# Retimed event schedule: rounds for the embedding-duo transposes, first-tile placement of the late duos, and rounds of the interleaved top MLP

A Trainium2 kernel in raw Bass, reviewed for correctness before it was run.

## The reference

~~~python
import numpy as np
import jax
import jax.numpy as jnp
def _softmax(x, axis=-1):
    return jax.nn.softmax(x, axis=axis)
def _gelu(x):
    return jax.nn.gelu(x, approximate=True)
def _silu(x):
    return jax.nn.silu(x)
def _sigmoid(x):
    return jax.nn.sigmoid(x)
def _layernorm(x, axis=-1, eps=1e-05):
    m = jnp.mean(x, axis=axis, keepdims=True)
    v = jnp.var(x, axis=axis, keepdims=True)
    return (x - m) / jnp.sqrt(v + eps)
def _scatter_add(tgt, idx, src, axis=0):
    return tgt.at[idx].add(src)
def _segment_sum(src, seg, n):
    return jax.ops.segment_sum(src, seg, n)
kernel_name = 'mk_dlrm_tower_d1_rec_r8_a99a77'
def setup_inputs(seed: int=0):
    np.random.seed(seed)
    _w = jnp.asarray
    def _rec_inputs():
        import jax
        import jax.numpy as jnp
        _tk = jax.random.key(seed)
        dense_ctx = jax.random.normal(jax.random.fold_in(_tk, 190), (2048, 16), jnp.float32)
        ids = jnp.stack([jax.random.randint(jax.random.fold_in(_tk, 200 + f), (2048,), 0, v, jnp.int32) for f, v in enumerate([125000, 1000, 1000, 1000, 12500, 1250, 12500, 1250, 1250, 1000, 1000, 125000, 12500, 125000, 12500, 1000, 1000, 12500, 12500, 12500, 1250, 12500, 1000, 1000, 1250, 1000, 1000, 1000, 1250, 1250, 1250, 1000])], axis=1)
        tbl_0 = 0.05 * jax.random.normal(jax.random.fold_in(_tk, 500 + 0), (125000, 64), jnp.float32)
        tbl_1 = 0.05 * jax.random.normal(jax.random.fold_in(_tk, 500 + 1), (1000, 64), jnp.float32)
        tbl_2 = 0.05 * jax.random.normal(jax.random.fold_in(_tk, 500 + 2), (1000, 64), jnp.float32)
        tbl_3 = 0.05 * jax.random.normal(jax.random.fold_in(_tk, 500 + 3), (1000, 64), jnp.float32)
        tbl_4 = 0.05 * jax.random.normal(jax.random.fold_in(_tk, 500 + 4), (12500, 64), jnp.float32)
        tbl_5 = 0.05 * jax.random.normal(jax.random.fold_in(_tk, 500 + 5), (1250, 64), jnp.float32)
        tbl_6 = 0.05 * jax.random.normal(jax.random.fold_in(_tk, 500 + 6), (12500, 64), jnp.float32)
        tbl_7 = 0.05 * jax.random.normal(jax.random.fold_in(_tk, 500 + 7), (1250, 64), jnp.float32)
        tbl_8 = 0.05 * jax.random.normal(jax.random.fold_in(_tk, 500 + 8), (1250, 64), jnp.float32)
        tbl_9 = 0.05 * jax.random.normal(jax.random.fold_in(_tk, 500 + 9), (1000, 64), jnp.float32)
        tbl_10 = 0.05 * jax.random.normal(jax.random.fold_in(_tk, 500 + 10), (1000, 64), jnp.float32)
        tbl_11 = 0.05 * jax.random.normal(jax.random.fold_in(_tk, 500 + 11), (125000, 64), jnp.float32)
        tbl_12 = 0.05 * jax.random.normal(jax.random.fold_in(_tk, 500 + 12), (12500, 64), jnp.float32)
        tbl_13 = 0.05 * jax.random.normal(jax.random.fold_in(_tk, 500 + 13), (125000, 64), jnp.float32)
        tbl_14 = 0.05 * jax.random.normal(jax.random.fold_in(_tk, 500 + 14), (12500, 64), jnp.float32)
        tbl_15 = 0.05 * jax.random.normal(jax.random.fold_in(_tk, 500 + 15), (1000, 64), jnp.float32)
        tbl_16 = 0.05 * jax.random.normal(jax.random.fold_in(_tk, 500 + 16), (1000, 64), jnp.float32)
        tbl_17 = 0.05 * jax.random.normal(jax.random.fold_in(_tk, 500 + 17), (12500, 64), jnp.float32)
        tbl_18 = 0.05 * jax.random.normal(jax.random.fold_in(_tk, 500 + 18), (12500, 64), jnp.float32)
        tbl_19 = 0.05 * jax.random.normal(jax.random.fold_in(_tk, 500 + 19), (12500, 64), jnp.float32)
        tbl_20 = 0.05 * jax.random.normal(jax.random.fold_in(_tk, 500 + 20), (1250, 64), jnp.float32)
        tbl_21 = 0.05 * jax.random.normal(jax.random.fold_in(_tk, 500 + 21), (12500, 64), jnp.float32)
        tbl_22 = 0.05 * jax.random.normal(jax.random.fold_in(_tk, 500 + 22), (1000, 64), jnp.float32)
        tbl_23 = 0.05 * jax.random.normal(jax.random.fold_in(_tk, 500 + 23), (1000, 64), jnp.float32)
        tbl_24 = 0.05 * jax.random.normal(jax.random.fold_in(_tk, 500 + 24), (1250, 64), jnp.float32)
        tbl_25 = 0.05 * jax.random.normal(jax.random.fold_in(_tk, 500 + 25), (1000, 64), jnp.float32)
        tbl_26 = 0.05 * jax.random.normal(jax.random.fold_in(_tk, 500 + 26), (1000, 64), jnp.float32)
        tbl_27 = 0.05 * jax.random.normal(jax.random.fold_in(_tk, 500 + 27), (1000, 64), jnp.float32)
        tbl_28 = 0.05 * jax.random.normal(jax.random.fold_in(_tk, 500 + 28), (1250, 64), jnp.float32)
        tbl_29 = 0.05 * jax.random.normal(jax.random.fold_in(_tk, 500 + 29), (1250, 64), jnp.float32)
        tbl_30 = 0.05 * jax.random.normal(jax.random.fold_in(_tk, 500 + 30), (1250, 64), jnp.float32)
        tbl_31 = 0.05 * jax.random.normal(jax.random.fold_in(_tk, 500 + 31), (1000, 64), jnp.float32)
        _rk = jax.random.fold_in(_tk, 7)
        W_top1 = 0.0441942 * jax.random.normal(jax.random.fold_in(_tk, 801), (512, 512), jnp.float32)
        W_top2 = 0.0441942 * jax.random.normal(jax.random.fold_in(_tk, 802), (512, 256), jnp.float32)
        W_top3 = 0.0625 * jax.random.normal(jax.random.fold_in(_tk, 803), (256, 1), jnp.float32)
        b_top1 = jnp.zeros((512,), jnp.float32)
        b_top2 = jnp.zeros((256,), jnp.float32)
        return (dense_ctx, ids, tbl_0, tbl_1, tbl_2, tbl_3, tbl_4, tbl_5, tbl_6, tbl_7, tbl_8, tbl_9, tbl_10, tbl_11, tbl_12, tbl_13, tbl_14, tbl_15, tbl_16, tbl_17, tbl_18, tbl_19, tbl_20, tbl_21, tbl_22, tbl_23, tbl_24, tbl_25, tbl_26, tbl_27, tbl_28, tbl_29, tbl_30, tbl_31, W_top1, b_top1, W_top2, b_top2, W_top3)
    dense_ctx, ids, tbl_0, tbl_1, tbl_2, tbl_3, tbl_4, tbl_5, tbl_6, tbl_7, tbl_8, tbl_9, tbl_10, tbl_11, tbl_12, tbl_13, tbl_14, tbl_15, tbl_16, tbl_17, tbl_18, tbl_19, tbl_20, tbl_21, tbl_22, tbl_23, tbl_24, tbl_25, tbl_26, tbl_27, tbl_28, tbl_29, tbl_30, tbl_31, W_top1, b_top1, W_top2, b_top2, W_top3 = _rec_inputs()
    def _L0_rec_setup():
        import jax, jax.numpy as jnp
        import numpy as np
        FIELDS = 32
        EMBED = 64
        BATCH = 1024
        PAIR = FIELDS * (FIELDS - 1) // 2
        def _pair_ids(fields):
            pairs = np.array([(i, j) for i in range(fields - 1) for j in range(i + 1, fields)], dtype=np.int32)
            return (jnp.asarray(pairs[:, 0]), jnp.asarray(pairs[:, 1]))
        key = jax.random.key(seed)
        k1, k2 = jax.random.split(key)
        inputs = jax.random.normal(k1, (BATCH, FIELDS, EMBED), dtype=jnp.float32)
        w = 0.05 * jax.random.normal(k2, (PAIR, EMBED, EMBED), dtype=jnp.float32)
        return {'inputs': inputs, 'w': w}
    _L0_rec_all = _L0_rec_setup()
    _L0_rec_in = {k: v for k, v in _L0_rec_all.items() if k in ('w',)}
    del _L0_rec_all
    return {'dense_ctx': dense_ctx, 'ids': ids, 'tbl_0': tbl_0, 'tbl_1': tbl_1, 'tbl_2': tbl_2, 'tbl_3': tbl_3, 'tbl_4': tbl_4, 'tbl_5': tbl_5, 'tbl_6': tbl_6, 'tbl_7': tbl_7, 'tbl_8': tbl_8, 'tbl_9': tbl_9, 'tbl_10': tbl_10, 'tbl_11': tbl_11, 'tbl_12': tbl_12, 'tbl_13': tbl_13, 'tbl_14': tbl_14, 'tbl_15': tbl_15, 'tbl_16': tbl_16, 'tbl_17': tbl_17, 'tbl_18': tbl_18, 'tbl_19': tbl_19, 'tbl_20': tbl_20, 'tbl_21': tbl_21, 'tbl_22': tbl_22, 'tbl_23': tbl_23, 'tbl_24': tbl_24, 'tbl_25': tbl_25, 'tbl_26': tbl_26, 'tbl_27': tbl_27, 'tbl_28': tbl_28, 'tbl_29': tbl_29, 'tbl_30': tbl_30, 'tbl_31': tbl_31, 'W_top1': W_top1, 'b_top1': b_top1, 'W_top2': W_top2, 'b_top2': b_top2, 'W_top3': W_top3, 'L0_rec_w': _L0_rec_in['w']}
def reference(dense_ctx, ids, tbl_0, tbl_1, tbl_2, tbl_3, tbl_4, tbl_5, tbl_6, tbl_7, tbl_8, tbl_9, tbl_10, tbl_11, tbl_12, tbl_13, tbl_14, tbl_15, tbl_16, tbl_17, tbl_18, tbl_19, tbl_20, tbl_21, tbl_22, tbl_23, tbl_24, tbl_25, tbl_26, tbl_27, tbl_28, tbl_29, tbl_30, tbl_31, W_top1, b_top1, W_top2, b_top2, W_top3, L0_rec_w):
    import jax
    import jax.numpy as jnp
    def _L0_rec_ref(inputs, w):
        import jax, jax.numpy as jnp
        import numpy as np
        FIELDS = 32
        EMBED = 64
        BATCH = 1024
        PAIR = FIELDS * (FIELDS - 1) // 2
        def _pair_ids(fields):
            pairs = np.array([(i, j) for i in range(fields - 1) for j in range(i + 1, fields)], dtype=np.int32)
            return (jnp.asarray(pairs[:, 0]), jnp.asarray(pairs[:, 1]))
        ids_x, ids_y = _pair_ids(FIELDS)
        p = inputs[:, ids_x, :]
        q = inputs[:, ids_y, :]
        pw = jnp.einsum('bpi,pij->bpj', p, w)
        out = jnp.einsum('bpj,bpj->bp', pw, q)
        return out
    e = jnp.stack([tbl_0[ids[:, 0]], tbl_1[ids[:, 1]], tbl_2[ids[:, 2]], tbl_3[ids[:, 3]], tbl_4[ids[:, 4]], tbl_5[ids[:, 5]], tbl_6[ids[:, 6]], tbl_7[ids[:, 7]], tbl_8[ids[:, 8]], tbl_9[ids[:, 9]], tbl_10[ids[:, 10]], tbl_11[ids[:, 11]], tbl_12[ids[:, 12]], tbl_13[ids[:, 13]], tbl_14[ids[:, 14]], tbl_15[ids[:, 15]], tbl_16[ids[:, 16]], tbl_17[ids[:, 17]], tbl_18[ids[:, 18]], tbl_19[ids[:, 19]], tbl_20[ids[:, 20]], tbl_21[ids[:, 21]], tbl_22[ids[:, 22]], tbl_23[ids[:, 23]], tbl_24[ids[:, 24]], tbl_25[ids[:, 25]], tbl_26[ids[:, 26]], tbl_27[ids[:, 27]], tbl_28[ids[:, 28]], tbl_29[ids[:, 29]], tbl_30[ids[:, 30]], tbl_31[ids[:, 31]]], axis=1)
    z = _L0_rec_ref(e, L0_rec_w)
    z = z.reshape(z.shape[0], -1)
    h = jnp.concatenate([z, dense_ctx], axis=1)
    h = jnp.maximum(h @ W_top1 + b_top1, 0.0)
    h = jnp.maximum(h @ W_top2 + b_top2, 0.0)
    y = h @ W_top3
    return y
_drawn_inputs = setup_inputs
def setup_inputs(seed=0):
    import zlib
    import numpy as np
    out = dict(_drawn_inputs(seed))
    spreads = {'b_top1': (0.0, 0.1), 'b_top2': (0.0, 0.1)}
    factors = {'tbl_0': 6.305,
     'tbl_1': 5.962,
     'tbl_2': 5.844,
     'tbl_3': 5.538,
     'tbl_4': 4.872,
     'tbl_5': 6.279,
     'tbl_6': 5.496,
     'tbl_7': 4.922,
     'tbl_8': 5.735,
     'tbl_9': 5.592,
     'tbl_10': 5.69,
     'tbl_11': 5.374,
     'tbl_12': 5.344,
     'tbl_13': 5.157,
     'tbl_14': 5.902,
     'tbl_15': 5.59,
     'tbl_16': 5.172,
     'tbl_17': 5.959,
     'tbl_18': 5.068,
     'tbl_19': 5.357,
     'tbl_20': 5.117,
     'tbl_21': 5.738,
     'tbl_22': 5.961,
     'tbl_23': 5.823,
     'tbl_24': 5.973,
     'tbl_25': 5.197,
     'tbl_26': 5.745,
     'tbl_27': 5.66,
     'tbl_28': 5.843,
     'tbl_29': 5.661,
     'tbl_30': 5.509,
     'tbl_31': 6.114}
    for name, (base, spread) in spreads.items():
        noise = np.random.default_rng([zlib.crc32(name.encode()), seed]).standard_normal(out[name].shape)
        drawn = base * np.exp(spread * noise) if base else spread * noise
        out[name] = jnp.asarray(drawn.astype(out[name].dtype))
    for name, factor in factors.items():
        out[name] = (out[name] * factor).astype(out[name].dtype)
    return out
~~~

## The kernel before

This version passed the check below.

~~~python
from contextlib import ExitStack
import concourse.bass as bass
from concourse import mybir
BATCH, FIELDS, EMBED, CTX = 2048, 32, 64, 16
HID1, HID2 = 512, 256
P = 128
TILE = 512
TILES = BATCH // TILE
SUBS = TILE // P
DUOS = FIELDS // 2
PAIRS = FIELDS * (FIELDS - 1) // 2
KTILES = 4
MLP_STEPS = HID1 // P + HID2 // P + 1
GATHERS = 16 * 2 * SUBS
def pair_index(i, j):
    return i * (FIELDS - 1) - i * (i - 1) // 2 + j - i - 1
def order_units():
    units = [(m, q) for m in range(DUOS - 2, 0, -1) for q in range(DUOS - 1, m, -1)]
    units += [(m, m) for m in range(DUOS - 2, -1, -2)]
    return units + [(0, q) for q in range(DUOS - 1, 0, -1)]
UNITS = order_units()
NUNIT = len(UNITS)
FIRST_OF_DUO = [min(u for u, mq in enumerate(UNITS) if m in mq or (mq[0] == mq[1] == m - 1)) for m in range(DUOS)]
FINAL_OF_DUO = [max(u for u, mq in enumerate(UNITS) if m in mq or (mq[0] == mq[1] == m - 1)) for m in range(DUOS)]
ROUND = 4
ROUNDS = NUNIT // ROUND
ROUNDS_KT = ROUNDS // KTILES
W_PARTS = [(a, min(a + 16, NUNIT)) for a in (0, 1, 3, 6, 10, 15, 21)] + [(a, a + 20) for a in (28, 48, 68, 88, 108)]
W_PARTS = [(a, b) for (a, _), (b, _) in zip(W_PARTS, W_PARTS[1:] + [(NUNIT, 0)])]
MAIN = 3
P_SLOTS = 8
LAG = 4
E_SLOTS = 24
G_SLOTS = 8
def z_row(u, x, upper):
    kt, c = divmod(2 * u + x, 64)
    s, g = divmod(c, 4)
    return kt * P + 32 * g + 2 * s + upper
def w1_rows():
    rows, ctx = [0] * (KTILES * P), 0
    for u, (m, q) in enumerate(UNITS):
        for x in range(2):
            for upper in range(2):
                if m != q:
                    rows[z_row(u, x, upper)] = pair_index(2 * m + x, 2 * q + upper)
                elif upper != x:
                    k = m + 1 - x
                    rows[z_row(u, x, upper)] = pair_index(2 * k, 2 * k + 1)
                else:
                    rows[z_row(u, x, upper)] = PAIRS + ctx
                    ctx += 1
    return rows
DUO_ROUNDS = (-4, -3, -2, -1, 0, 1, 2, 5, 7, 9, 11, 13, 16, 19, 22, 25)
MLP_ROUNDS = (3, 4, 6, 8, 10, 12, 14)
def order_events():
    due = {}
    for t in range(TILES):
        for j, r in enumerate(DUO_ROUNDS):
            m = DUOS - 1 - j
            at = t * NUNIT + ROUND * r if t else FIRST_OF_DUO[m] - (j > 6)
            due.setdefault(at, []).append(("duo", t, m))
        if t:
            for n, r in enumerate(MLP_ROUNDS):
                due.setdefault(t * NUNIT + ROUND * r, []).append(("mlp", t - 1, n))
    ev = []
    for t in range(TILES):
        for u in range(NUNIT):
            ev += due.get(t * NUNIT + u, [])
            ev.append(("unit", t, u))
            if u % ROUND == LAG - 1:
                r = t * ROUNDS + u // ROUND - 1
                if r >= 0:
                    ev.append(("reduce", r // ROUNDS, r % ROUNDS))
                    if r % ROUNDS_KT == ROUNDS_KT - 1:
                        ev.append(("z", r // ROUNDS, r % ROUNDS // ROUNDS_KT))
    ev += [("reduce", TILES - 1, ROUNDS - 1), ("z", TILES - 1, KTILES - 1)]
    return ev + [("mlp", TILES - 1, n) for n in range(MLP_STEPS)]
EVENTS = order_events()
EVICTED = {}
for _e in EVENTS:
    if _e[0] in ("duo", "mlp"):
        EVICTED[_e] = len(EVICTED) + 1
def dlrm_tower(nc, const, ids, wsrc, w1, w2, w3, b1, b2, ctx_t, tables, out):
    F32, I32 = mybir.dt.float32, mybir.dt.int32
    ALU, ACT = mybir.AluOpType, mybir.ActivationFunctionType
    LOW, UP = slice(0, EMBED), slice(EMBED, P)
    with ExitStack() as stack:
        def sb(name, shape, dt=F32):
            return stack.enter_context(nc.sbuf_tensor(name, shape, dt))
        def sem(name):
            return stack.enter_context(nc.semaphore(name))
        const_sb = sb("const_sb", [P, const.shape[1]])
        ident = const_sb[:, 0:P]
        sel = const_sb[:, P:P + 62]
        ctx_sel = const_sb[0:CTX, P + 62:].rearrange("p (g n) -> p g n", n=32)
        idx = sb("idx", [P, TILES, FIELDS * SUBS], I32)
        emb = sb("emb", [P, G_SLOTS, SUBS, P])
        e_t = sb("e_t", [P, E_SLOTS, TILE])
        w_sb = sb("w_sb", [P, NUNIT, P])
        prod = sb("prod", [P, 2 * P_SLOTS, TILE])
        ctx_y = sb("ctx_y", [33, BATCH])
        ctx_sb, y_sb = ctx_y[0:CTX, :], ctx_y[32:33, :]
        z_sb = sb("z_sb", [P, KTILES, TILE])
        h1 = sb("h1", [P, HID1 // P, TILE])
        h2 = sb("h2", [P, HID2 // P, TILE])
        w1_sb = sb("w1_sb", [P, KTILES, HID1])
        w2_sb = sb("w2_sb", [P, HID1 // P, HID2])
        w3_sb = sb("w3_sb", [P, HID2 // P])
        b1_sb = sb("b1_sb", [P, HID1 // P])
        b2_sb = sb("b2_sb", [P, HID2 // P])
        main_ps = stack.enter_context(nc.psum_tensor("main_ps", [P, 2 * MAIN, TILE], F32))
        z_ps = stack.enter_context(nc.psum_tensor("z_ps", [P, TILE], F32))
        x_ps = stack.enter_context(nc.psum_tensor("x_ps", [P, TILE], F32))
        const_in = sem("const_in")
        mlp_in = sem("mlp_in")
        ctx_in = sem("ctx_in")
        idx_in = [sem("idx_first"), sem("idx_rest")]
        w_in = [sem(f"w_in{k}") for k in range(len(W_PARTS))]
        gathered = [sem(f"gathered{s}") for s in range(G_SLOTS)]
        transposed = sem("transposed")
        evicted = sem("evicted")
        mains = sem("mains")
        products = sem("products")
        reduced = sem("reduced")
        z_out = sem("z_out")
        mlp_ps = sem("mlp_ps")
        y_out = sem("y_out")
        block = stack.enter_context(nc.Block())
        def duo_number(t, m):
            return DUOS * t + DUOS - 1 - m
        def e_duo(t, m, n=1):
            s = duo_number(t, m) % E_SLOTS
            return e_t[:, s:s + n, :]
        def mlp_bank(t, n):
            return main_ps[:, n, :] if t == TILES - 1 and n < 2 * MAIN else x_ps[:, :]
        @block.gpsimd
        def _(pool):
            pool.wait_ge(idx_in[0], 16)
            pool.nop(nofuse=True)
            for t in range(TILES):
                if t == 1:
                    pool.wait_ge(idx_in[1], 16)
                    pool.nop(nofuse=True)
                for m in range(DUOS - 1, -1, -1):
                    n = duo_number(t, m)
                    if n >= G_SLOTS:
                        pool.wait_ge(transposed, n - G_SLOTS + 1)
                        pool.nop(nofuse=True)
                    for odd in range(2):
                        f = 2 * m + odd
                        for s in range(SUBS):
                            pool.indirect_dma_start(
                                out=emb[:, n % G_SLOTS, s, odd * EMBED:(odd + 1) * EMBED], out_offset=None,
                                in_=tables[f], in_offset=bass.IndirectOffsetOnAxis(
                                    ap=idx[:, t, f * SUBS + s:f * SUBS + s + 1], axis=0),
                            ).then_inc(gathered[n % G_SLOTS], 16)
            for s in range(G_SLOTS):
                pool.wait_ge(gathered[s], GATHERS * (TILES * DUOS // G_SLOTS))
        @block.sync
        def _(sp):
            sp.dma_start(idx[:, 0, :], ids[:, 0, :]).then_inc(idx_in[0], 16)
            sp.dma_start(const_sb[:, :], const).then_inc(const_in, 16)
            for k, (a, b) in enumerate(W_PARTS):
                sp.dma_start(w_sb[:, a:b, :], wsrc[:, a:b, :]).then_inc(w_in[k], 16)
                if k == 6:
                    sp.dma_start(idx[:, 1:, :], ids[:, 1:, :]).then_inc(idx_in[1], 16)
                    sp.dma_start(ctx_sb[:, :], ctx_t).then_inc(ctx_in, 16)
            for dst, src in ((w1_sb, w1), (w2_sb, w2)):
                sp.dma_start(dst[:, :, :], src).then_inc(mlp_in, 16)
            for dst, src in ((w3_sb, w3), (b1_sb, b1), (b2_sb, b2)):
                sp.dma_start(dst[:, :], src).then_inc(mlp_in, 16)
            sp.wait_ge(evicted, EVICTED["mlp", TILES - 1, MLP_STEPS - 1])
            sp.dma_start(out, y_sb[:, :]).then_inc(y_out, 16)
            sp.wait_ge(y_out, 16)
        @block.tensor
        def _(pe):
            def transpose_duo(t, m):
                n = duo_number(t, m)
                pe.wait_ge(gathered[n % G_SLOTS], GATHERS * (n // G_SLOTS + 1))
                before = EVICTED["duo", t, m] - 1
                if before:
                    pe.wait_ge(evicted, before)
                for s in range(SUBS):
                    last = nc.tensor.transpose(x_ps[:, s * P:(s + 1) * P], emb[:, n % G_SLOTS, s, :], ident)
                last.then_inc(transposed, 1)
            def main_products(t, u):
                m, q = UNITS[u]
                for d in range(DUOS):
                    if FIRST_OF_DUO[d] == u:
                        pe.wait_ge(evicted, EVICTED["duo", t, d])
                for k, (a, _) in enumerate(W_PARTS):
                    if t == 0 and u == a:
                        pe.wait_ge(w_in[k], 16)
                done = NUNIT * t + u - MAIN + 1
                if done > 0:
                    pe.wait_ge(products, done)
                slot = 2 * ((NUNIT * t + u) % MAIN)
                even, odd = (e_duo(t, m + 1), e_duo(t, m)) if m == q else (e_duo(t, m), e_duo(t, m))
                nc.tensor.matmul(main_ps[:, slot, :], w_sb[LOW, u, :], even[LOW, 0, :], start=True, stop=True)
                nc.tensor.matmul(main_ps[:, slot + 1, :], w_sb[UP, u, :], odd[UP, 0, :], start=True, stop=True)\
                  .then_inc(mains, 1)
            def reduce_round(t, r):
                kt = r // ROUNDS_KT
                if r % ROUNDS_KT == 0 and KTILES * t + kt > 0:
                    pe.wait_ge(z_out, KTILES * t + kt)
                pe.wait_ge(products, NUNIT * t + ROUND * (r + 1))
                if r == ROUNDS - 1 and t == 0:
                    pe.wait_ge(ctx_in, 16)
                for k in range(2 * ROUND):
                    c = 2 * ROUND * (r % ROUNDS_KT) + k
                    s, g = divmod(c, 4)
                    last = nc.tensor.matmul(z_ps[32 * g:32 * g + 32, :], sel[:, 30 - 2 * s:62 - 2 * s],
                                            prod[:, (2 * (NUNIT * t + ROUND * r) + k) % (2 * P_SLOTS), :], start=(s == 0), stop=(s == 15 and r < ROUNDS - 1))
                if r == ROUNDS - 1:
                    for g in range(4):
                        last = nc.tensor.matmul(z_ps[32 * g:32 * g + 32, :], ctx_sel[:, g, :],
                                                ctx_sb[:, t * TILE:(t + 1) * TILE], start=False, stop=True)
                last.then_inc(reduced, 1)
            def mlp(t, n):
                bank = mlp_bank(t, n)
                if t == 0 and n == 0:
                    pe.wait_ge(mlp_in, 5 * 16)
                pe.wait_ge(evicted, EVICTED["mlp", t, 0] - 1 if t == TILES - 1 and n else EVICTED["mlp", t, n] - 1)
                if t == TILES - 1:
                    pe.wait_ge(products, NUNIT * TILES)
                if n < HID1 // P:
                    w, x, m = w1_sb, z_sb, n
                elif n < MLP_STEPS - 1:
                    w, x, m = w2_sb, h1, n - HID1 // P
                else:
                    w, x, m = w3_sb, h2, 0
                depth = HID2 // P if x is h2 else KTILES
                for k in range(depth):
                    if n == 0 and k in (0, KTILES - 1):
                        pe.wait_ge(z_out, KTILES * (t + 1) - (k == 0))
                    if n == HID1 // P:
                        pe.wait_ge(evicted, EVICTED["mlp", t, k])
                    if x is h2:
                        pe.wait_ge(evicted, EVICTED["mlp", t, HID1 // P + k])
                        lhs, dst = w3_sb[:, k:k + 1], bank[0:1, :]
                    else:
                        lhs, dst = w[:, k, m * P:(m + 1) * P], bank[:, :]
                    last = nc.tensor.matmul(dst, lhs, x[:, k, :], start=(k == 0), stop=(k == depth - 1))
                last.then_inc(mlp_ps, 1)
            pe.wait_ge(const_in, 16)
            for kind, t, n in EVENTS:
                if kind == "duo":
                    transpose_duo(t, n)
                elif kind == "unit":
                    main_products(t, n)
                elif kind == "reduce":
                    reduce_round(t, n)
                elif kind == "mlp":
                    mlp(t, n)
        @block.vector
        def _(dve):
            for t in range(TILES):
                for u, (m, q) in enumerate(UNITS):
                    n = NUNIT * t + u
                    dve.wait_ge(mains, n + 1)
                    if n >= P_SLOTS:
                        dve.wait_ge(reduced, (n - P_SLOTS) // ROUND + 1)
                    e_q = e_duo(t, m + 1, 2) if m == q else e_duo(t, q).to_broadcast([P, 2, TILE])
                    slot, s = 2 * (n % MAIN), 2 * (n % P_SLOTS)
                    nc.vector.tensor_tensor(prod[:, s:s + 2, :], main_ps[:, slot:slot + 2, :], e_q, ALU.mult)\
                      .then_inc(products, 1)
        @block.scalar
        def _(act):
            def keep_duo(t, m):
                act.wait_ge(transposed, duo_number(t, m) + 1)
                past = duo_number(t, m) - E_SLOTS
                if past >= 0:
                    act.wait_ge(products, NUNIT * (past // DUOS) + FINAL_OF_DUO[DUOS - 1 - past % DUOS] + 1)
                nc.scalar.activation(e_duo(t, m)[:, 0, :], x_ps[:, :], ACT.Copy).then_inc(evicted, 1)
            def z_tile(t, kt):
                act.wait_ge(reduced, ROUNDS * t + ROUNDS_KT * (kt + 1))
                if kt == 0 and t > 0:
                    act.wait_ge(mlp_ps, MLP_STEPS * (t - 1) + HID1 // P)
                nc.scalar.activation(z_sb[:, kt, :], z_ps[:, :], ACT.Copy).then_inc(z_out, 1)
            def mlp(t, n):
                if t == 0 and n == 0:
                    act.wait_ge(mlp_in, 5 * 16)
                act.wait_ge(mlp_ps, MLP_STEPS * t + n + 1)
                bank = mlp_bank(t, n)
                if n < HID1 // P:
                    ins = nc.scalar.activation(h1[:, n, :], bank[:, :], ACT.Relu, bias=b1_sb[:, n:n + 1])
                elif n < MLP_STEPS - 1:
                    m = n - HID1 // P
                    ins = nc.scalar.activation(h2[:, m, :], bank[:, :], ACT.Relu, bias=b2_sb[:, m:m + 1])
                else:
                    ins = nc.scalar.activation(y_sb[:, t * TILE:(t + 1) * TILE], bank[0:1, :], ACT.Copy)
                ins.then_inc(evicted, 1)
            for kind, t, n in EVENTS:
                if kind == "duo":
                    keep_duo(t, n)
                elif kind == "z":
                    z_tile(t, n)
                elif kind == "mlp":
                    mlp(t, n)
def kernel(**inputs):
    import numpy as np
    import concourse.bacc as bacc
    from concourse.bass_utils import run_bass_kernel_spmd
    nc = bacc.Bacc("TRN2", target_bir_lowering=False, num_devices=1)
    a = {k: np.asarray(v) for k, v in inputs.items()}
    rows = w1_rows()
    const = np.zeros((P, P + 62 + 32 * 4), np.float32)
    const[:, :P] = np.eye(P, dtype=np.float32)
    const[:EMBED, P + 30] = 1
    const[EMBED:, P + 31] = 1
    for f in range(CTX):
        g, n = divmod(rows.index(PAIRS + f) % P, 32)
        const[f, P + 62 + 32 * g + n] = 1
    pair = a["L0_rec_w"]
    w = np.zeros((P, NUNIT, P), np.float32)
    for u, (m, q) in enumerate(UNITS):
        if m != q:
            for x in range(2):
                for upper in range(2):
                    w[64 * x:64 * x + 64, u, 64 * upper:64 * upper + 64] = pair[pair_index(2 * m + x, 2 * q + upper)]
        else:
            w[:64, u, 64:] = pair[pair_index(2 * m + 2, 2 * m + 3)]
            w[64:, u, :64] = pair[pair_index(2 * m, 2 * m + 1)].T
    arrays = {
        "const": const,
        "ids": a["ids"].reshape(TILES, SUBS, P, FIELDS).transpose(2, 0, 3, 1).reshape(P, TILES, FIELDS * SUBS),
        "w": w,
        "w1": a["W_top1"][rows].reshape(KTILES, P, HID1).transpose(1, 0, 2),
        "w2": a["W_top2"].reshape(HID1 // P, P, HID2).transpose(1, 0, 2),
        "w3": a["W_top3"].reshape(HID2 // P, P).T,
        "b1": a["b_top1"].reshape(HID1 // P, P).T,
        "b2": a["b_top2"].reshape(HID2 // P, P).T,
        "ctx": a["dense_ctx"].T,
    }
    for f in range(FIELDS):
        arrays[f"tbl_{f}"] = a[f"tbl_{f}"]
    arrays = {f"in_{k}": np.ascontiguousarray(v) for k, v in arrays.items()}
    ap = {k: nc.dram_tensor(k, v.shape, mybir.dt.from_np(v.dtype), kind="ExternalInput").ap()
          for k, v in arrays.items()}
    out = nc.dram_tensor("out_y", (1, BATCH), mybir.dt.float32, kind="ExternalOutput").ap()
    dlrm_tower(nc, ap["in_const"], ap["in_ids"], ap["in_w"], ap["in_w1"], ap["in_w2"], ap["in_w3"], ap["in_b1"],
               ap["in_b2"], ap["in_ctx"], [ap[f"in_tbl_{f}"] for f in range(FIELDS)], out)
    r = run_bass_kernel_spmd(nc, [arrays], core_ids=[0])
    return r.results[0]["out_y"].reshape(BATCH, 1)
~~~

## The change

The change spreads the work that shares the `x_ps` bank more evenly over a batch tile. From the second tile on, the transposes of a tile's duos start up to eight rounds before the tile begins and then mostly come every second round, and the MLP steps of the previous tile take the rounds in between. In the first tile the last three duos move slightly earlier, so they no longer wait until just before first use and stay ahead of the second tile's early duos. Gathers should then run further ahead, and TensorE should meet fewer stalls on ScalarE evictions.

~~~diff
--- before.py
+++ after.py
@@ -49,16 +49,16 @@
                 else:
                     rows[z_row(u, x, upper)] = PAIRS + ctx
                     ctx += 1
     return rows
-DUO_ROUNDS = (-4, -3, -2, -1, 0, 1, 2, 5, 7, 9, 11, 13, 16, 19, 22, 25)
-MLP_ROUNDS = (3, 4, 6, 8, 10, 12, 14)
+DUO_ROUNDS = (-8, -6, -4, -3, -1, 1, 3, 5, 7, 9, 11, 13, 15, 17, 19, 21)
+MLP_ROUNDS = (2, 4, 6, 8, 10, 12, 14)
 def order_events():
     due = {}
     for t in range(TILES):
         for j, r in enumerate(DUO_ROUNDS):
             m = DUOS - 1 - j
-            at = t * NUNIT + ROUND * r if t else FIRST_OF_DUO[m] - (j > 6)
+            at = t * NUNIT + ROUND * r if t else min(FIRST_OF_DUO[m] - (j > 6), ROUND * (r + 2) if j > 12 else NUNIT)
             due.setdefault(at, []).append(("duo", t, m))
         if t:
             for n, r in enumerate(MLP_ROUNDS):
                 due.setdefault(t * NUNIT + ROUND * r, []).append(("mlp", t - 1, n))
~~~

## The check

The check is the build for the chip, then a run in the instruction-level simulator with its race detector on. The run must end, and the outputs must be finite and agree with the reference within bounds. The ways it can end:

A. it passes
B. a data race: two accesses to the same memory (SBUF, PSUM or DRAM) that nothing orders, a PSUM bank conflict among them
C. a semaphore race: a wait that different increments can meet, or an increment or clear that is not ordered with a wait and can change what the wait sees
D. deadlock or hang: instructions wait on each other for ever, whether the build finds the cycle, the simulator stops, or the run times out
E. NaN or inf turns up in an output or on the way
F. wrong values: finite, but they differ from the reference by more than the check allows
G. a read of memory that was never written or still holds another tile's data, or an access out of bounds
H. the build refuses the kernel: no space, an operand or instruction that the hardware rules do not allow, or a check of the builder such as low-precision accumulation
I. the chip stops the program with an error

## The review, before the run

Only `DUO_ROUNDS`, `MLP_ROUNDS` and the `at` expression change. TensorE and ScalarE still derive their order from `EVENTS`, and the `evicted` waits of TensorE and Sync their values from `EVICTED`. The risk is an order those waits do not support.

**Duo order.** The `transposed`, `gathered` and slot arithmetic assumes transposes run in `duo_number` order.
- Tile 0 now gives 0, 0, 1, 3, 6, 10, 15, 20, 27, 35, 44, 54, 65, then min(77, 76)=76, min(90, 84)=84 and min(111, 92)=92.
- Later tiles give offsets -32, -24, -16, -12, -4, 4, 12, 20, …, 84.
- Tile 1 begins at 96, after tile 0's 92. Later tiles end at 84, before the next tile's 96.
- The order is strictly monotone where it matters. Without the `min`, duo 0 of tile 0 would land at 111, behind tile 1's first duos; the new term closes that.

**Duo before first use.** First uses for m=10 down to 0 are 10, 15, 21, 28, 36, 45, 55, 66, 78, 91 and 112. The new slots are 4, 12, 20, 28, 36, 44, 52, 60, 68, 76 and 84. The ties at 28 and 36 are safe because `ev += due.get(...)` precedes the unit. So `pe.wait_ge(evicted, EVICTED["duo", t, d])` always names an eviction whose transpose TensorE has already issued.

**`x_ps` sharing.** Duos sit at 4, 12, 20, … and MLP steps at 8, 16, …, 56. Each TensorE writer first waits for `EVICTED[...] - 1`. ScalarE, the only incrementer of `evicted`, walks the same list. The count ends at 64+28=92, with no ambiguous wait.

**`e_t` reuse, 24 slots.** A duo with j<8 replaces one from tile t-2. With j≥8 it replaces tile t-1's duo j-8, whose last unit is 113+(j-8). The event falls at unit 28 or later of tile t, so the `products` wait in `keep_duo` can be met. It orders both readers: VectorE directly, TensorE through `mains`. Tile 1's early duos, numbers 16 to 20, go to slots never used before. Diagonal units start on an even slot, so two slots never wrap.

**`emb` reuse.** Pool waits `transposed >= n - G_SLOTS + 1` before refilling. Each `gathered` semaphore gains 128 per use, and the next use cannot start before TensorE has passed the previous wait.

**`z_sb` and the earlier MLP start.** This place deserves the least trust. The final reduce and z event of tile t-1 come after unit 3 of tile t, and `mlp(t-1, 0)` now comes before unit 8. It still waits `z_out` for 4t-1 at k=0 and 4t at k=3. The layer-one steps fall at 8, 16, 24 and 32. The next overwrite, `z_tile(t, 0)`, follows unit 35 and waits `mlp_ps >= 7(t-1)+4`, which those four steps supply. `z_ps` reuse waits `z_out` as before.

**`h1` and `h2`.** ScalarE writes the next tile's values only after `mlp_ps` passes `MLP_STEPS * t + n + 1`. TensorE's in-order completion then covers every earlier read. The last tile's use of `main_ps` still waits for all 512 products.

**Deadlock.** Every ScalarE wait on `reduced`, `transposed` or `mlp_ps` is fed by TensorE's part of the same event or by an event earlier in the list. TensorE's waits on `evicted` and `z_out` also point backward. VectorE at unit n-3 needs (n-7)//4 rounds reduced, and n//4-1 are issued before unit n; for n=4k+3 both equal k-1, so the pipeline closes, unchanged.

**Event keys.** Every `at` is an integer from 0 to 511, so no event is dropped, and later-tile keys are multiples of four. Duo and MLP events stay unique.

**Numerics, shapes, layout.** The weight packing, `w1_rows`, PSUM flags and accumulation order within each group do not change.

Chances: A 95%, B 1.5%, C 0.5%, D 1.5%, E 0.2%, F 0.5%, G 0.5%, H 0.2%, I 0.1%.
Forecast: A.

## The result

The version passed the check. It also gave the right result on a Trainium2 chip.

## An earlier try

An earlier version of this change deadlocked:

~~~text
DeadlockException: Deadlock detected!
simulate(): machine quiescent with 25 timeline(s) still parked — deadlock:
  core 0 I-1736: parked on SemWait { wait: SyncWait { sync_type: semaphore, id: 126, ant_name: Some("evicted"), wait_mode: sem_ge_imm, wait_value: Some(92), wait_reg: None }, receive_overhead_ns: 0 }
  core 0 I-2308: parked on DeviceAcquire { device: Engine { engine: PE, component: WAIT_STAGE }, role: OTHER, parts: DeviceParts { mask: 65535, mode: 0 } }
  core 0 I-2308: parked on SemWait { wait: SyncWait { sync_type: semaphore, id: 126, ant_name: Some("evicted"), wait_mode: sem_ge_imm, wait_value: Some(15), wait_reg: None }, receive_overhead_ns: 29 }
  core 0 I-2309: parked on DeviceAcquire { device: Engine { engine: PE, component: WAIT_STAGE }, role: OTHER, parts: DeviceParts { mask: 65535, mode: 0 } }
  core 0 I-2310: parked on DeviceAcquire { device: Engine { engine: PE, component: WAIT_STAGE }, role: OTHER, parts: DeviceParts { mask: 65535, mode: 0 } }
  core 0 I-2311: parked on DeviceAcquire { device: Engine { engine: PE, component: WAIT_STAGE }, role: OTHER, parts: DeviceParts { mask: 65535, mode: 0 } }
[cut]
~~~

From that version to this one:

~~~diff
--- before.py
+++ after.py
@@ -50,14 +50,14 @@
                     rows[z_row(u, x, upper)] = PAIRS + ctx
                     ctx += 1
     return rows
-DUO_ROUNDS = (-12, -10, -8, -6, -4, -2, 0, 2, 4, 6, 8, 10, 12, 15, 18, 22)
-MLP_ROUNDS = (3, 5, 7, 9, 11, 13, 14)
+DUO_ROUNDS = (-8, -6, -4, -3, -1, 1, 3, 5, 7, 9, 11, 13, 15, 17, 19, 21)
+MLP_ROUNDS = (2, 4, 6, 8, 10, 12, 14)
 def order_events():
     due = {}
     for t in range(TILES):
         for j, r in enumerate(DUO_ROUNDS):
             m = DUOS - 1 - j
-            at = t * NUNIT + ROUND * r if t else FIRST_OF_DUO[m] - (j > 6)
+            at = t * NUNIT + ROUND * r if t else min(FIRST_OF_DUO[m] - (j > 6), ROUND * (r + 2) if j > 12 else NUNIT)
             due.setdefault(at, []).append(("duo", t, m))
         if t:
             for n, r in enumerate(MLP_ROUNDS):
~~~

## Which parts matter

Each of these was run through the same check:

- the change without its part at lines 53 to 54 (from `DUO_ROUNDS = (-4, -3, -2, -1, 0, 1, 2, 5, 7, 9, 11, 13, 16, 19, 22, 25`) of the kernel before: passed the check
- the change without its part at lines 60 to 60 (from `at = t * NUNIT + ROUND * r if t else FIRST_OF_DUO[m] - (j > 6)`) of the kernel before: deadlocked ("DeadlockException: Deadlock detected! / simulate(): machine quiescent with 14 timeline(s) still parked — deadlock: /   core 0 I-1736: parked on SemWait { wait: SyncWait { sync_type: semaphore, id: 126, ant_name: Some("evicted"), wait_mode: sem_ge_imm, wait_value: Some(92), wait_reg: None }, receive_overhead_ns: 0 }")

## Why

**Duo order decides this change.** `transposed` is a bare count. `keep_duo` reads it as an identity: `act.wait_ge(transposed, duo_number(t, m) + 1)`. Pool does the same with `pool.wait_ge(transposed, n - G_SLOTS + 1)`. Both are right only if `EVENTS` lists the duos in `duo_number` order, also across tiles.

In this version tile 0's last three duos fall at units 76, 84 and 92, and tile 1 begins at 128 - 32 = 96. Later tiles end at offset 84 and the next begins at 96. The order never crosses. In rounds, the next tile starts at -8 + 32 = 24, against 21 + 2 = 23 for tile 0's last and 21 for a later tile's.

**The earlier try shows the failure.** There tile 1 began at unit 80. Duo numbers came at 77 (13), 80 (16), 88 (17), 90 (14), 96 (18), 104 (19) and 111 (15).
- TensorE transposed 16 as its fifteenth, so `transposed` stood at 15.
- ScalarE, at the same event, needed 17 and could not make the fifteenth eviction.
- TensorE went on to the transpose at 88, where `before = EVICTED["duo", t, m] - 1` gives 15.

The printed parked TensorE wait is `evicted` at 15, which fits. The missing counts come from transposes at and behind that point, so neither engine moves.

Its later tiles crossed as well: round 22 is unit 88, round -12 of the next tile is unit 80. The `min` alone would still have put tile 0's last duo at 96, behind 80, so those rounds would still cross (not run).

**The left-out parts agree.**
- Old `at` with the new rounds deadlocked. Tile 0's duo 0 lands at 111, behind tile 1's duos at 96 and 104. ScalarE at the event of 96 needs 17 transposes, and TensorE has issued 16. By counting, ScalarE's `("z", 0, 2)` after unit 99 is stuck behind it. TensorE then stops after unit 103 in `reduce_round`, waiting for `z_out` 3, with its next transpose still ahead of it. The printed excerpt shows only the final wait for 92, so the stopping place is counted, not printed.
- New `at` with the old rounds passed: tile 0 ends at 108 and tile 1 begins at 112. The kernel before had 111 against 112, a margin of one unit.

So the `min` term is needed by the new rounds, and the new rounds are not needed for correctness.

**Duo before first use.** Offsets 28 and 36 tie with the first uses. `ev += due.get(t * NUNIT + u, [])` comes before the unit is appended, so the transpose is issued first. One round later for either would make TensorE wait on an eviction it has not yet fed (not run).

**`z_sb` and the earlier MLP.** The last z event of tile t-1 follows unit 3 of tile t. The first MLP step now precedes unit 8. Round 0 would put that step ahead of the z event in ScalarE's list, while TensorE needs `z_out` 4t: a cycle (not run). The fourth step at unit 32 precedes `z_tile(t, 0)` after unit 35, which waits `MLP_STEPS * (t - 1) + HID1 // P`.

**`x_ps`, `e_t`, `emb`.**
- A duo or MLP step that writes `x_ps` waits until earlier evictions from that bank are counted.
- An `e_t` slot is rewritten only after the `products` count that covers its last unit. For j of 8 or more that unit belongs to the previous tile and the event falls at offset 28 or later.
- `emb` refills follow `transposed`, which is safe because the order is monotone.

**Not settled.** No run above times the kernel, so whether stalls shrank is open. Each neighbouring slip marked not run rests on counting alone.

## On a chip

The simulator's timing need not match the chip's. The result above says that a Trainium2 chip also gave the right answer, but it covers only what was run there. The PSUM page says two engines on one bank and quadrant at once raise an error and can return wrong data; in the code the `evicted`, `transposed` and `mlp_ps` waits keep `x_ps` out of that case whatever the timing.

## The review in hindsight

The forecast was right. The step that decided it was the count of keys across the tile boundary, with the sentence "Without the `min`, duo 0 of tile 0 would land at 111, behind tile 1's first duos; the new term closes that." The run with that part left out deadlocked, and the earlier try shows the same kind of crossing. The review also named why order matters: the `transposed`, `gathered` and slot arithmetic assumes `duo_number` order. Its total of 92 evictions matches the wait printed in both failures.

One ranking is open to question, though the review's reasoning at both places held. The review gave the least trust to "`z_sb` and the earlier MLP start", while both printed deadlocks are in variants of this change that cross the duo order between tiles. It also stopped at "behind tile 1's first duos" without following `keep_duo` to the cycle: ScalarE asks for a count that only TensorE's later transposes can supply.

## What to carry to other kernels

When a schedule table is retimed and a semaphore counts completions, check that events still occur in the order of the numbers that the waits compute, above all where one tile's last event meets the next tile's first. Here an overlap of the two deadlocked twice; in the left-out-part run, the term that moves the first tile's late events ahead of the next tile's early ones was the whole difference from the version that passed. If the first trip has its own placement rule, compare it with the new table separately, because a table that is in order in steady state can still cross there.
